# A change to a kernel

A Trainium2 kernel in raw Bass. Each change is traced through the code before it is run; then its result is given, and at the end why.

## The inputs

From the reference program:

~~~python
kernel_name = 'mk_adaln_d1_jaxref_r8_c58ec4'
~~~

The reference program's inputs, by name, type and shape:

~~~text
L0_attn_x: float32 [8, 512, 128]
L0_attn_wq: float32 [1024, 128]
L0_attn_wk: float32 [1024, 128]
L0_attn_wv: float32 [1024, 128]
L0_attn_wo: float32 [128, 1024]
L0_ffn_g_shared: float32 [128]
L0_ffn_W1_s: float32 [2, 128, 512]
L0_ffn_b1_s: float32 [2, 512]
L0_ffn_W2_s: float32 [2, 512, 128]
L0_ffn_b2_s: float32 [2, 128]
L0_ffn_g_routed: float32 [128]
L0_ffn_W1_r: float32 [8, 128, 512]
L0_ffn_b1_r: float32 [8, 512]
L0_ffn_W2_r: float32 [8, 512, 128]
L0_ffn_b2_r: float32 [8, 128]
L0_ffn_centroids: float32 [128, 8]
L0_c: float32 [8, 128]
L0_wmod: float32 [128, 768]
~~~

## The kernel

This version passes the check below. Parts that the changes do not touch are left out, as marked.

~~~python
from contextlib import ExitStack
import concourse.bass as bass
from concourse import mybir
F32 = mybir.dt.float32
F32R = mybir.dt.float32r
ACT = mybir.ActivationFunctionType
ALU = mybir.AluOpType
AX = mybir.AxisListType
ds = bass.ds
P = 128
BATCH, SEQ, C = 8, 512, 128
HEADS, DH = 16, 64
CHUNKS = HEADS
GT = SEQ // HEADS
NPOS = GT * CHUNKS
QUADS = BATCH * SEQ // P
GQ = P // GT
QB = SEQ // P
IT = NPOS // P
KQ = GQ * IT
PAIR = 2
KN = PAIR * KQ
GN = PAIR * GQ
E_S, E_R, HID = 2, 8, 512
E = E_S + E_R
HT = HID // P
EPS_LN = 1e-5
EPS_RMS = float(2.0 ** -23)
NEG = -1.0
TOPK = 2
RING_S, RING_T, RING_P = 2, 2, 4
STEPS = QUADS // PAIR
T_LAG = 3
QK_AT, V_AT = (0, 4, 8, 12), (2, 5, 9, 11)
Y_AT = (13, 15)
PV_LAG = 10
FN, PN = 4 * PAIR, GN // 2
RING_G, RING_O = 4, 3
class Count:
    def __init__(self, eng, n):
        self.eng, self.n = eng, n
    def __call__(self, sem, per, count):
        if isinstance(self.n, int):
            if self.n * per + count > 0:
                self.eng.wait_ge(sem, self.n * per + count)
        else:
            self.eng.wait_ge(sem, self.n * per + count)
def chain(eng, sem):
    seen = [0]
    def link(ins):
        seen[0] += 1
        ins.then_inc(sem, 1)
        eng.wait_ge(sem, seen[0])
    return link
def prepare(nc, t, dram):
    with ExitStack() as ctx:
        sem = lambda name: ctx.enter_context(nc.semaphore(name))
        sb = lambda name, shape, dt=F32: ctx.enter_context(nc.sbuf_tensor(name, shape, dt))
# ... lines 59 to 61 left out
        modB_copied, var_ready, std_ready, z_ready, zT_done, hT_ready = map(
            sem, ("modB_copied", "var_ready", "std_ready", "z_ready", "zT_done", "hT_ready"))
# ... lines 64 to 69 left out
        pmod = ctx.enter_context(nc.psum_tensor("pmod", [P, 2, 512], F32))
        pT = ctx.enter_context(nc.psum_tensor("pT", [P, 2, 512], F32))
        pm = ctx.enter_context(nc.psum_tensor("pm", [P, 2, BATCH], F32))
        block = ctx.enter_context(nc.Block())
        @block.sync
        def _(sp):
            sp.dma_start(cT[:], dram["cT"]).then_inc(loaded_c, 16)
            sp.dma_start(wmod[:], dram["wmod"]).then_inc(loaded_c, 16)
            sp.dma_start(t["x"][:], dram["x"].rearrange("(q p) c -> p q c", p=P)).then_inc(loaded_x, 16)
            for name in ("wq", "wk", "wv", "wo"):
                sp.dma_start(t[name][:], dram[name + "T"]).then_inc(loaded_w, 16)
            sp.wait_ge(loaded_w, 4 * 16)
            sp.wait_ge(loaded_x, 16)
        @block.gpsimd
        def _(pool):
            link = chain(pool, pchain)
            link(pool.memset(t["ident"][:], 0.0))
            pool.affine_select(out=t["ident"][:], in_=t["ident"][:], compare_op=ALU.not_equal, fill=1.0,
                               base=0, pattern=[[-1, P]], channel_multiplier=1).then_inc(ident_ready, 1)
            link(pool.memset(t["hT"][:, QUADS:QUADS + 2, :], 0.0))
        @block.scalar
        def _(act):
            act.wait_ge(loaded_c, 32)
            act.activation(ec[:], cT[:], ACT.Exp, scale=NEG).then_inc(exp_c, 1)
            for b in range(BATCH):
                act.wait_ge(modB_done, b + 1)
                act.activation(t["modB"][:, :, b, :], pmod[:, b % 2, :].rearrange("p (k c) -> p k c", c=C),
                               ACT.Copy).then_inc(modB_copied, 1)
            act.wait_ge(var_ready, 1)
            act.activation(t["rstd"][:], t["var"][:], ACT.Sqrt).then_inc(std_ready, 1)
        @block.tensor
        def _(pe):
            pe.wait_ge(silu_ready, 1)
            for k in range(2):
                mm = pe.matmul(pm[:, k, :], wmod[:, k * C:(k + 1) * C], sc[:], start=True, stop=True)
            mm.then_inc(modT_done, 1)
            pe.wait_ge(silu_ready, 2)
            for b in range(BATCH):
                if b >= 2:
                    pe.wait_ge(modB_copied, b - 1)
                pe.matmul(pmod[:, b % 2, :], scB[:, b, :], wmod[:, 2 * C:6 * C], start=True,
                          stop=True).then_inc(modB_done, 1)
            pe.wait_ge(ident_ready, 1)
            for b in range(BATCH):
                pe.wait_ge(z_ready, b + 1)
                if b >= 2:
                    pe.wait_ge(hT_ready, b - 1)
                for q in range(QB):
                    mm = pe.transpose(pT[:, b % 2, q * P:(q + 1) * P], z[:, b % 2, q, :], t["ident"][:])
                mm.then_inc(zT_done, 1)
        @block.vector
        def _(dve):
            link = chain(dve, dchain)
            dve.wait_ge(exp_c, 1)
            link(dve.tensor_scalar(ec[:], ec[:], 1.0, None, ALU.add))
            link(dve.reciprocal(ec[:], ec[:]))
            dve.tensor_tensor(sc[:], ec[:], cT[:], ALU.mult).then_inc(silu_ready, 1)
            dve.wait_ge(silu_ready, 1)
            dve.tensor_copy(scB[:], sc[:].unsqueeze(2).to_broadcast([P, BATCH, P])).then_inc(silu_ready, 1)
            dve.wait_ge(loaded_x, 16)
            layernorm_stats(dve, link, t)
            dve.tensor_scalar(t["var"][:], t["var"][:], EPS_LN, None, ALU.add).then_inc(var_ready, 1)
            dve.wait_ge(modT_done, 1)
            link(dve.tensor_copy(t["saT"][:], pm[:, 0, :]))
            link(dve.tensor_scalar(t["caT"][:], pm[:, 1, :], 1.0, None, ALU.add))
            dve.wait_ge(std_ready, 1)
            link(dve.reciprocal(t["rstd"][:], t["rstd"][:]))
            for b in range(BATCH + 1):
                if b < BATCH:
                    if b >= 2:
                        dve.wait_ge(zT_done, b - 1)
                    for q in range(QB):
                        k = b * QB + q
                        ins = dve.tensor_scalar(z[:, b % 2, q, :], t["x"][:, k, :], t["mean"][:, k:k + 1],
                                                t["rstd"][:, k:k + 1], ALU.subtract, ALU.mult)
                    ins.then_inc(z_ready, 1)
                if b >= 1:
                    dve.wait_ge(zT_done, b)
                    dve.tensor_scalar(t["hT"][:, (b - 1) * QB:b * QB, :].rearrange("p q c -> p (q c)"),
                                      pT[:, (b - 1) % 2, :], t["caT"][:, b - 1:b], t["saT"][:, b - 1:b],
                                      ALU.mult, ALU.add).then_inc(hT_ready, 1)
            dve.wait_ge(loaded_w, 4 * 16)
            link(dve.tensor_scalar(t["wq"][:], t["wq"][:], float(DH) ** -0.5, None, ALU.mult))
            dve.wait_ge(modB_copied, BATCH)
            for k in (0, 3):
                g = t["modB"][:, k, :, :]
                link(dve.tensor_scalar(gsign[:], g, 0.0, 2.0, ALU.is_ge, ALU.mult))
                link(dve.tensor_scalar(gsign[:], gsign[:], -1.0, None, ALU.add))
                link(dve.tensor_tensor(g, g, gsign[:], ALU.mult))
                link(dve.tensor_scalar(g, g, 0.25, None, ALU.max))
                link(dve.tensor_tensor(g, g, gsign[:], ALU.mult))
            link(dve.tensor_scalar(t["modB"][:, 2, :, :], t["modB"][:, 2, :, :], 1.0, None, ALU.add))
def layernorm_stats(dve, link, t):
    st = t["stats"]
    for q in range(QUADS):
        ins = dve.bn_stats(st[:, q, :], t["x"][:, q, :])
    link(ins)
    me, m2e, mo, m2o = (st[:, :, k] for k in (1, 2, 4, 5))
    link(dve.tensor_tensor(t["mean"][:], me, mo, ALU.add))
    link(dve.tensor_tensor(t["var"][:], me, mo, ALU.subtract))
    link(dve.tensor_scalar(t["mean"][:], t["mean"][:], 0.5, None, ALU.mult))
    link(dve.scalar_tensor_tensor(out=t["var"][:], in0=t["var"][:], scalar=C / 4.0, in1=t["var"][:],
                                  op0=ALU.mult, op1=ALU.mult))
    link(dve.tensor_tensor(t["var"][:], t["var"][:], m2e, ALU.add))
    link(dve.tensor_tensor(t["var"][:], t["var"][:], m2o, ALU.add))
    link(dve.tensor_scalar(t["var"][:], t["var"][:], 1.0 / C, None, ALU.mult))
def attend(nc, t):
    with ExitStack() as ctx:
        sem = lambda name: ctx.enter_context(nc.semaphore(name))
        sb = lambda name, shape, dt=F32: ctx.enter_context(nc.sbuf_tensor(name, shape, dt))
        psum = lambda name, n: ctx.enter_context(nc.psum_tensor(name, [P, n, 512], F32))
# ... lines 181 to 188 left out
        Q = sb("Q", [P, 2, GQ, NPOS], F32R)
        KH = sb("KH", [P, 2, GQ, NPOS], F32R)
        KL = sb("KL", [P, 2, GQ, NPOS], F32R)
        V = sb("V", [P, 2, GQ, IT, DH])
        prob = sb("prob", [P, RING_P, NPOS])
        PT = sb("PT", [P, GQ, IT, NPOS])
        O = sb("O", [P, CHUNKS // 2, P])
# ... lines 196 to 199 left out
        hT, ident = t["hT"], t["ident"]
        HALF = (slice(0, DH), slice(DH, P))
        def within(n, per, index):
            return not isinstance(n, int) or 0 <= n * per + index < STEPS * per
        def fill_of(k):
            return 4 * (k // KQ + 1) + QK_AT.index(k % KQ)
# ... lines 206 to 279 left out
        def by_group(rows):
            return ps_qk[rows, 0, :].rearrange("p (c g t) -> p c g t", c=4, g=GQ)
        def into_groups(buf, rows, par, half, odd):
            v = buf[rows, par, :, :].rearrange("p g (c o t) -> p o c g t", o=2, t=GT)
            return v[:, odd, 4 * half:4 * half + 4]
# ... lines 285 to 388 left out
        block = ctx.enter_context(nc.Block())
        @block.sync
        def _(sp):
            copy_keys(sp, -1, 1)
            with sp.Fori(0, STEPS) as n:
                for quad in range(PAIR):
                    copy_keys(sp, n, quad)
            sp.wait_ge(k_copied, 64 * (QUADS + 1))
        @block.tensor
        def _(pe):
            for k in range(KQ, KN):
                project(pe, -1, k)
            steps(pe, pe_tile)
            for k in range(KQ + 1):
                pe_tile(pe, STEPS, k)
        @block.scalar
        def _(act):
            for k in range(KQ, KN):
                act_project(act, -1, k)
            steps(act, act_tile)
            for k in range(KQ + 1):
                act_tile(act, STEPS, k)
        @block.vector
        def _(dve):
            for k in range(KQ, KN):
                dve_project(dve, -1, k)
            steps(dve, dve_tile)
            for k in range(KQ + 1):
                dve_tile(dve, STEPS, k)
        @block.gpsimd
        def _(pool):
            for quad in range(2):
                pool.tensor_copy(hq[:, quad, :], hT[:, quad, :]).then_inc(hq_ready, 1)
            steps(pool, pool_tile)
def route(nc, t, dram):
    with ExitStack() as ctx:
        sem = lambda name: ctx.enter_context(nc.semaphore(name))
        sb = lambda name, shape, dt=F32: ctx.enter_context(nc.sbuf_tensor(name, shape, dt))
        (w1_loaded, w_loaded, lower_ready, var_ready, std_ready, u_ready, ms_ready, mse_ready, rms_ready, un_ready,
         tr_done, uT_ready, unT_ready, logit_done, logit_ready, expl) = map(
            sem, ("w1_loaded", "w_loaded", "lower_ready", "var_ready2", "std_ready2", "u_ready", "ms_ready", "mse_ready",
# ... lines 430 to 433 left out
        un = sb("un", [P, 2, QB, C])
# ... lines 435 to 437 left out
        lower = sb("lower", [P, E_R, E_R])
        gt_, eq = sb("gt_", [P, QUADS, E_R, E_R]), sb("eq", [P, QUADS, E_R, E_R])
        rank, ssum = sb("rank", [P, QUADS, E_R]), sb("ssum", [P, QUADS])
        p_u = ctx.enter_context(nc.psum_tensor("p_u", [P, 2, 512], F32))
        p_n = ctx.enter_context(nc.psum_tensor("p_n", [P, 2, 512], F32))
        p_l = ctx.enter_context(nc.psum_tensor("p_l", [P, 2, 512], F32))
        block = ctx.enter_context(nc.Block())
        x, y = t["x"], t["hT"]
        @block.sync
        def _(sp):
            for name in ("cent", "g2"):
                sp.dma_start(t[name][:], dram[name]).then_inc(w_loaded, 16)
            for e in range(E_S):
                sp.dma_start(t["w1"][:, e, :], dram["w1s"][e]).then_inc(w1_loaded, 16)
                sp.dma_start(t["w2"][:, e, :, :], dram["w2s"][e].rearrange("(h p) c -> p h c", p=P)).then_inc(w_loaded, 16)
            for e in range(E_R):
                sp.dma_start(t["w1"][:, E_S + e, :], dram["w1r"][e]).then_inc(w1_loaded, 16)
                sp.dma_start(t["w2"][:, E_S + e, :, :], dram["w2r"][e].rearrange("(h p) c -> p h c", p=P)).then_inc(w_loaded, 16)
            sp.dma_start(t["b1"][:, 0:E_S * HT], dram["b1s"]).then_inc(w_loaded, 16)
            sp.dma_start(t["b1"][:, E_S * HT:], dram["b1r"]).then_inc(w_loaded, 16)
            sp.dma_start(t["b2"][0:E_S, :], dram["b2s"]).then_inc(w_loaded, 16)
            sp.dma_start(t["b2"][E_S:E, :], dram["b2r"]).then_inc(w_loaded, 16)
            sp.wait_ge(w_loaded, 16 * (6 + E))
        @block.gpsimd
        def _(pool):
            link = chain(pool, pchain)
            link(pool.memset(lower[:], 1.0))
            pool.affine_select(out=lower[:], in_=lower[:], compare_op=ALU.is_gt, fill=0.0, base=0,
                               pattern=[[1, E_R], [-1, E_R]], channel_multiplier=0).then_inc(lower_ready, 1)
        @block.scalar
        def _(act):
            act.wait_ge(var_ready, 1)
            act.activation(t["rstd"][:], t["var"][:], ACT.Sqrt).then_inc(std_ready, 1)
            for k in range(QUADS):
                if k % QB == 0:
                    act.wait_ge(u_ready, k // QB + 1)
                if k >= 2:
                    act.wait_ge(ms_ready, k - 1)
                act.activation(sq[:, k % 2, :], t["u"][:, k, :], ACT.Square, accum_out=ms[:, k:k + 1]).then_inc(ms_ready, 1)
            act.wait_ge(mse_ready, 1)
            act.activation(rr[:], rr[:], ACT.Sqrt).then_inc(rms_ready, 1)
            for b in range(BATCH + 1):
                if b < BATCH:
                    act.wait_ge(tr_done, b + 1)
                    if b >= 2:
                        act.wait_ge(logit_done, b - 1)
                    act.activation(uT[:, b % 2, :], p_u[:, b % 2, :], ACT.Copy).then_inc(uT_ready, 1)
                if b >= 1:
                    act.wait_ge(logit_done, b)
                    act.activation(logit[:, (b - 1) * QB:b * QB, :],
                                   p_l[:, (b - 1) % 2, 0:QB * E_R].rearrange("p (q e) -> p q e", e=E_R),
                                   ACT.Copy).then_inc(logit_ready, 1)
            act.wait_ge(logit_ready, BATCH)
            act.activation(logit[:], logit[:], ACT.Exp, scale=NEG).then_inc(expl, 1)
        @block.tensor
        def _(pe):
            pe.wait_ge(w_loaded, 16 * (6 + E))
            for b in range(BATCH + 1):
                if b < BATCH:
                    pe.wait_ge(un_ready, b + 1)
                    if b >= 2:
                        pe.wait_ge(uT_ready, b - 1)
                        pe.wait_ge(unT_ready, b - 1)
                    for q in range(QB):
                        pe.transpose(p_u[:, b % 2, q * P:(q + 1) * P], t["u"][:, b * QB + q, :], t["ident"][:])
                        mm = pe.transpose(p_n[:, b % 2, q * P:(q + 1) * P], un[:, b % 2, q, :], t["ident"][:])
                    mm.then_inc(tr_done, 1)
                if b >= 1:
                    pe.wait_ge(uT_ready, b)
                    if b >= 3:
                        pe.wait_ge(logit_ready, b - 2)
                    for q in range(QB):
                        mm = pe.matmul(p_l[:, (b - 1) % 2, q * E_R:(q + 1) * E_R], uT[:, (b - 1) % 2, q * P:(q + 1) * P],
                                       t["cent"][:], start=True, stop=True)
                    mm.then_inc(logit_done, 1)
        @block.vector
        def _(dve):
            link = chain(dve, dchain)
            def spread(k, b):
                return t["modB"][:, k, b, :].unsqueeze(1).to_broadcast([P, QB, C])
# ... lines 518 to 524 left out
            link(ins)
            layernorm_stats(dve, link, t)
            dve.tensor_scalar(t["var"][:], t["var"][:], EPS_LN, None, ALU.add).then_inc(var_ready, 1)
            dve.wait_ge(std_ready, 1)
            link(dve.reciprocal(t["rstd"][:], t["rstd"][:]))
            for b in range(BATCH):
# ... lines 531 to 541 left out
            for b in range(BATCH + 1):
                if b < BATCH:
                    if b >= 2:
                        dve.wait_ge(tr_done, b - 1)
                    for k in range(b * QB, (b + 1) * QB):
                        ins = dve.tensor_scalar(un[:, b % 2, k % QB, :], t["u"][:, k, :], rr[:, k:k + 1], None, ALU.mult)
                    ins.then_inc(un_ready, 1)
                if b >= 1:
                    dve.wait_ge(tr_done, b)
                    dve.tensor_copy(t["unT"][:, (b - 1) * 512:b * 512], p_n[:, (b - 1) % 2, :]).then_inc(unT_ready, 1)
            dve.wait_ge(w1_loaded, 16 * E)
            dve.wait_ge(w_loaded, 16 * (6 + E))
            link(dve.tensor_scalar(t["w1"][:, 0:E_S, :], t["w1"][:, 0:E_S, :], t["g2"][:, 0:1], None, ALU.mult))
            link(dve.tensor_scalar(t["w1"][:, E_S:E, :], t["w1"][:, E_S:E, :], t["g2"][:, 1:2], None, ALU.mult))
# ... lines 556 to 573 left out
            link(dve.memset(t["gate"][:, :, 0:E_S], 1.0))
            link(dve.tensor_tensor(t["gate"][:, :, E_S:E], rank[:], ssum[:].unsqueeze(2).to_broadcast([P, QUADS, E_R]),
                                   ALU.mult))
def mix(nc, t, dram):
    with ExitStack() as ctx:
        sem = lambda name: ctx.enter_context(nc.semaphore(name))
        sb = lambda name, shape, dt=F32: ctx.enter_context(nc.sbuf_tensor(name, shape, dt))
        h_done, g_ready, w2_done, out_taken, gq_ready, gT_done, gT_ready, acc_ready, res_ready, stored = map(
            sem, ("h_done", "g_ready", "w2_done", "out_taken", "gq_ready", "gT_done", "gT_ready", "acc_ready",
                  "res_ready", "stored"))
        G = sb("G", [P, RING_G, 512])
        acc = sb("acc", [P, QB, C])
        res = sb("res", [P, QB, C])
        gq = sb("gq", [P, QB, E])
        gT = sb("gT", [E, QB, P])
        p_h = ctx.enter_context(nc.psum_tensor("p_h", [P, RING_G, 512], F32))
        p_o = ctx.enter_context(nc.psum_tensor("p_o", [P, RING_O, 512], F32))
        p_g = ctx.enter_context(nc.psum_tensor("p_g", [P, 512], F32))
        block = ctx.enter_context(nc.Block())
        units = [(e, h) for e in range(E) for h in range(HT)]
        U = len(units)
        SUMS = 1 + E_R
        sum_of = lambda e: max(0, e - E_S + 1)
        closes = lambda u: units[u][1] == HT - 1 and units[u][0] >= E_S - 1
        @block.gpsimd
        def _(pool):
            with pool.Fori(0, BATCH) as b:
                pool.wait_ge(gT_done, b + 1)
                pool.tensor_copy(gq[:], t["gate"][:, ds(b * QB, QB), :]).then_inc(gq_ready, 1)
        @block.tensor
        def _(pe):
            pe.sem_inc(w2_done, RING_G)
            pe.sem_inc(gT_done, 1)
            with pe.Fori(0, BATCH) as b:
                pe.wait_ge(gq_ready, b + 1)
                for q in range(QB):
                    mm = pe.transpose(p_g[0:E, q * P:(q + 1) * P], gq[:, q, :], t["ident"][:])
                mm.then_inc(gT_done, 1)
                def second(u):
                    e, h = units[u]
                    s = sum_of(e)
                    first = h == 0 and e in (0, *range(E_S, E))
                    if first:
                        pe.wait_ge(out_taken, b * SUMS + s + 1)
                    if u == 0:
                        pe.wait_ge(gT_ready, b + 1)
                        for q in range(QB):
                            pe.matmul(p_o[:, s % RING_O, q * P:(q + 1) * P], gT[:, q, :], t["b2"][:], start=(q == 0),
                                      stop=False, skip_group_check=True)
                    pe.wait_ge(g_ready, b * U + u + 1)
                    for q in range(QB):
                        mm = pe.matmul(p_o[:, s % RING_O, q * P:(q + 1) * P], G[:, u % RING_G, q * P:(q + 1) * P],
                                       t["w2"][:, e, h, :], start=(first and q == 0 and u > 0), stop=closes(u),
                                       skip_group_check=True)
                    mm.then_inc(w2_done, 1)
                for u in range(U + 1):
                    if u < U:
                        e, h = units[u]
                        pe.matmul(p_h[:, u % RING_G, :], t["w1"][:, e, h * P:(h + 1) * P],
                                  t["unT"][:, ds(b * 512, 512)], start=True, stop=True).then_inc(h_done, 1)
                    if u >= 1:
                        second(u - 1)
        @block.scalar
        def _(act):
            with act.Fori(0, BATCH) as b:
                for u in range(U):
                    act.wait_ge(w2_done, b * U + u + 1)
                    act.wait_ge(h_done, b * U + u + 1)
                    act.activation(G[:, u % RING_G, :], p_h[:, u % RING_G, :], ACT.Gelu,
                                   bias=t["b1"][:, u:u + 1]).then_inc(g_ready, 1)
        @block.vector
        def _(dve):
            dve.sem_inc(out_taken, RING_O)
            with dve.Fori(0, BATCH) as b:
                dve.wait_ge(gT_done, b + 2)
                dve.tensor_copy(gT[:].rearrange("e q p -> e (q p)"), p_g[0:E, :]).then_inc(gT_ready, 1)
                for s in range(SUMS):
                    last = (E_S + s) * HT
                    if s:
                        dve.wait_ge(acc_ready, b * SUMS + s)
                    dve.wait_ge(w2_done, b * U + last + RING_G)
                    bank = p_o[:, s % RING_O, :].rearrange("p (q c) -> p q c", c=C)
                    if s == 0:
                        ins = dve.tensor_tensor(acc[:], bank, t["u"][:, ds(b * QB, QB), :], ALU.add)
                    else:
                        for q in range(QB):
                            gate = t["gate"][:].rearrange("p q e -> p (q e)")[:, ds(b * (QB * E) + q * E + E_S + s - 1, 1)]
                            ins = dve.scalar_tensor_tensor(out=acc[:, q, :], in0=bank[:, q, :], scalar=gate,
                                                           in1=acc[:, q, :], op0=ALU.mult, op1=ALU.add)
                    ins.then_inc(acc_ready, 1)
                    dve.wait_ge(acc_ready, b * SUMS + s + 1)
                    dve.sem_inc(out_taken, 1)
                dve.wait_ge(stored, b * 16 + 16)
                dve.tensor_tensor(res[:], acc[:], t["modB"][:, 3, ds(b, 1), :].to_broadcast([P, QB, C]),
                                  ALU.mult).then_inc(res_ready, 1)
                dve.wait_ge(res_ready, b * 2 + 1)
                dve.tensor_tensor(res[:], res[:], t["x"][:, ds(b * QB, QB), :], ALU.add).then_inc(res_ready, 1)
        @block.sync
        def _(sp):
            sp.sem_inc(stored, 16)
            out = dram["out"].rearrange("(b q p) c -> b p q c", q=QB, p=P)
            with sp.Fori(0, BATCH) as b:
                sp.wait_ge(res_ready, b * 2 + 2)
                sp.dma_start(out[ds(b, 1)].rearrange("b p q c -> (b p) q c"), res[:]).then_inc(stored, 16)
            sp.wait_ge(stored, 16 * (BATCH + 1))
def program(nc, dram):
    with ExitStack() as ctx:
        t = {}
        def keep(name, shape, dt=F32):
            t[name] = ctx.enter_context(nc.sbuf_tensor("t_" + name, shape, dt))
# ... lines 684 to 692 left out
        with ExitStack() as first:
            for name in ("wq", "wk", "wv", "wo"):
                t[name] = first.enter_context(nc.sbuf_tensor("t_" + name, [P, CHUNKS * DH], F32))
# ... lines 696 to 698 left out
        keep("unT", [P, QUADS * P])
        keep("w1", [P, E, HID])
        keep("w2", [P, E, HT, C])
        keep("b1", [P, E * HT])
        keep("b2", [E, C])
        keep("cent", [P, E_R])
        keep("g2", [P, 2])
        keep("gate", [P, QUADS, E])
        route(nc, t, dram)
        mix(nc, t, dram)
def kernel(L0_attn_x, L0_attn_wq, L0_attn_wk, L0_attn_wv, L0_attn_wo, L0_ffn_g_shared, L0_ffn_W1_s, L0_ffn_b1_s,
           L0_ffn_W2_s, L0_ffn_b2_s, L0_ffn_g_routed, L0_ffn_W1_r, L0_ffn_b1_r, L0_ffn_W2_r, L0_ffn_b2_r,
           L0_ffn_centroids, L0_c, L0_wmod):
    import numpy as np
    import concourse.bacc as bacc
    from concourse.bass_utils import run_bass_kernel_spmd
    a = lambda v: np.asarray(v)
    arrays = {
        "x": a(L0_attn_x).reshape(BATCH * SEQ, C),
        "wqT": a(L0_attn_wq).T, "wkT": a(L0_attn_wk).T, "wvT": a(L0_attn_wv).T,
        "woT": a(L0_attn_wo).T.reshape(CHUNKS // 2, P, C).transpose(1, 0, 2).reshape(P, CHUNKS // 2 * C),
        "cT": a(L0_c).T, "wmod": a(L0_wmod),
        "g2": np.stack([a(L0_ffn_g_shared), a(L0_ffn_g_routed)], axis=1),
        "w1s": a(L0_ffn_W1_s), "w2s": a(L0_ffn_W2_s), "w1r": a(L0_ffn_W1_r), "w2r": a(L0_ffn_W2_r),
        "b1s": a(L0_ffn_b1_s).reshape(E_S * HT, P).T, "b1r": a(L0_ffn_b1_r).reshape(E_R * HT, P).T,
        "b2s": a(L0_ffn_b2_s), "b2r": a(L0_ffn_b2_r), "cent": a(L0_ffn_centroids),
    }
    arrays = {k + "_dram": np.ascontiguousarray(v) for k, v in arrays.items()}
    nc = bacc.Bacc("TRN2", target_bir_lowering=False, num_devices=1)
    dram = {k[:-5]: nc.dram_tensor(k, v.shape, F32, kind="ExternalInput").ap() for k, v in arrays.items()}
    dram["out"] = nc.dram_tensor("out_dram", (BATCH * SEQ, C), F32, kind="ExternalOutput").ap()
    program(nc, dram)
    r = run_bass_kernel_spmd(nc, [arrays], core_ids=[0])
    return r.results[0]["out_dram"].reshape(BATCH, SEQ, C)
~~~

## The check

Each version is built for the chip and then run in the instruction-level simulator with its race detector on. The run must end, and the outputs must be finite and agree with the reference within bounds. A version can fail by a data race, a semaphore race, a deadlock, NaN or inf, wrong values, a read of memory that it has not written, or a refusal by the build. The simulator fills memory that was never written with NaN and refuses most reads of bytes that still belong to an earlier tile.

## Change 1, to the kernel above

~~~diff
--- before.py
+++ after.py
@@ -3,6 +3,7 @@
 from concourse import mybir
 F32 = mybir.dt.float32
 F32R = mybir.dt.float32r
+BF16 = mybir.dt.bfloat16
 ACT = mybir.ActivationFunctionType
 ALU = mybir.AluOpType
 AX = mybir.AxisListType
@@ -35,7 +36,8 @@
 Y_AT = (13, 15)
 PV_LAG = 10
 FN, PN = 4 * PAIR, GN // 2
-RING_G, RING_O = 4, 3
+RING_H, RING_G, RING_Y, RING_W = 2, 4, 3, 4
+W2_LAG, Y_LAG, SEL, BACK = 2, 3, 2, 8
 class Count:
     def __init__(self, eng, n):
         self.eng, self.n = eng, n
@@ -424,9 +426,9 @@
     with ExitStack() as ctx:
         sem = lambda name: ctx.enter_context(nc.semaphore(name))
         sb = lambda name, shape, dt=F32: ctx.enter_context(nc.sbuf_tensor(name, shape, dt))
-        (w1_loaded, w_loaded, lower_ready, var_ready, std_ready, u_ready, ms_ready, mse_ready, rms_ready, un_ready,
+        (small_loaded, y_used, x_ready, unT_hi, lower_ready, var_ready, std_ready, u_ready, ms_ready, mse_ready, rms_ready, un_ready,
          tr_done, uT_ready, unT_ready, logit_done, logit_ready, expl) = map(
-            sem, ("w1_loaded", "w_loaded", "lower_ready", "var_ready2", "std_ready2", "u_ready", "ms_ready", "mse_ready",
+            sem, ("small_loaded", "y_used", "x_ready", "unT_hi", "lower_ready", "var_ready2", "std_ready2", "u_ready", "ms_ready", "mse_ready",
                   "rms_ready", "un_ready", "tr_done", "uT_ready", "unT_ready", "logit_done", "logit_ready", "expl"))
         dchain, pchain = sem("dve_chain_c"), sem("pool_chain_c")
         z = sb("z2", [P, 2, QB, C])
@@ -435,8 +437,9 @@
         ms, rr = sb("ms", [P, QUADS]), sb("rr", [P, QUADS])
         uT = sb("uT", [P, 2, 512])
         logit = sb("logit", [P, QUADS, E_R])
-        lower = sb("lower", [P, E_R, E_R])
-        gt_, eq = sb("gt_", [P, QUADS, E_R, E_R]), sb("eq", [P, QUADS, E_R, E_R])
+        lower = sb("lower", [P, E_R, E_R], BF16)
+        gt_, eq = sb("gt_", [P, QUADS, E_R, E_R], BF16), sb("eq", [P, QUADS, E_R, E_R], BF16)
+        gu = sb("gu", [P, QB, C])
         rank, ssum = sb("rank", [P, QUADS, E_R]), sb("ssum", [P, QUADS])
         p_u = ctx.enter_context(nc.psum_tensor("p_u", [P, 2, 512], F32))
         p_n = ctx.enter_context(nc.psum_tensor("p_n", [P, 2, 512], F32))
@@ -445,25 +448,27 @@
         x, y = t["x"], t["hT"]
         @block.sync
         def _(sp):
-            for name in ("cent", "g2"):
-                sp.dma_start(t[name][:], dram[name]).then_inc(w_loaded, 16)
-            for e in range(E_S):
-                sp.dma_start(t["w1"][:, e, :], dram["w1s"][e]).then_inc(w1_loaded, 16)
-                sp.dma_start(t["w2"][:, e, :, :], dram["w2s"][e].rearrange("(h p) c -> p h c", p=P)).then_inc(w_loaded, 16)
-            for e in range(E_R):
-                sp.dma_start(t["w1"][:, E_S + e, :], dram["w1r"][e]).then_inc(w1_loaded, 16)
-                sp.dma_start(t["w2"][:, E_S + e, :, :], dram["w2r"][e].rearrange("(h p) c -> p h c", p=P)).then_inc(w_loaded, 16)
-            sp.dma_start(t["b1"][:, 0:E_S * HT], dram["b1s"]).then_inc(w_loaded, 16)
-            sp.dma_start(t["b1"][:, E_S * HT:], dram["b1r"]).then_inc(w_loaded, 16)
-            sp.dma_start(t["b2"][0:E_S, :], dram["b2s"]).then_inc(w_loaded, 16)
-            sp.dma_start(t["b2"][E_S:E, :], dram["b2r"]).then_inc(w_loaded, 16)
-            sp.wait_ge(w_loaded, 16 * (6 + E))
+            for name in ("cent", "g2", "b1", "b2T"):
+                sp.dma_start(t[name][:], dram[name]).then_inc(small_loaded, 16)
+            sp.wait_ge(y_used, 1)
+            for e in range(RING_W):
+                load_expert(sp, t, dram, e)
+            sp.wait_ge(small_loaded, 4 * 16)
         @block.gpsimd
         def _(pool):
             link = chain(pool, pchain)
             link(pool.memset(lower[:], 1.0))
             pool.affine_select(out=lower[:], in_=lower[:], compare_op=ALU.is_gt, fill=0.0, base=0,
                                pattern=[[1, E_R], [-1, E_R]], channel_multiplier=0).then_inc(lower_ready, 1)
+            for b in range(BATCH):
+                sl = slice(b * QB, (b + 1) * QB)
+                pool.wait_ge(u_ready, b + 1)
+                if b:
+                    pool.wait_ge(x_ready, 2 * b)
+                gb = t["modB"][:, 3, b, :].unsqueeze(1).to_broadcast([P, QB, C])
+                pool.tensor_tensor(gu[:], t["u"][:, sl, :], gb, ALU.mult).then_inc(x_ready, 1)
+                pool.wait_ge(x_ready, 2 * b + 1)
+                pool.tensor_tensor(x[:, sl, :], x[:, sl, :], gu[:], ALU.add).then_inc(x_ready, 1)
         @block.scalar
         def _(act):
             act.wait_ge(var_ready, 1)
@@ -481,6 +486,7 @@
                     act.wait_ge(tr_done, b + 1)
                     if b >= 2:
                         act.wait_ge(logit_done, b - 1)
+                    act.activation(t["unH"][:, b * 512:(b + 1) * 512], p_n[:, b % 2, :], ACT.Copy).then_inc(unT_hi, 1)
                     act.activation(uT[:, b % 2, :], p_u[:, b % 2, :], ACT.Copy).then_inc(uT_ready, 1)
                 if b >= 1:
                     act.wait_ge(logit_done, b)
@@ -491,7 +497,7 @@
             act.activation(logit[:], logit[:], ACT.Exp, scale=NEG).then_inc(expl, 1)
         @block.tensor
         def _(pe):
-            pe.wait_ge(w_loaded, 16 * (6 + E))
+            pe.wait_ge(small_loaded, 4 * 16)
             for b in range(BATCH + 1):
                 if b < BATCH:
                     pe.wait_ge(un_ready, b + 1)
@@ -522,7 +528,8 @@
             for b in range(BATCH):
                 sl = slice(b * QB, (b + 1) * QB)
                 ins = dve.tensor_tensor(x[:, sl, :], x[:, sl, :], y[:, sl, :], ALU.add)
-            link(ins)
+            ins.then_inc(y_used, 1)
+            dve.wait_ge(y_used, 1)
             layernorm_stats(dve, link, t)
             dve.tensor_scalar(t["var"][:], t["var"][:], EPS_LN, None, ALU.add).then_inc(var_ready, 1)
             dve.wait_ge(std_ready, 1)
@@ -547,12 +554,10 @@
                         ins = dve.tensor_scalar(un[:, b % 2, k % QB, :], t["u"][:, k, :], rr[:, k:k + 1], None, ALU.mult)
                     ins.then_inc(un_ready, 1)
                 if b >= 1:
-                    dve.wait_ge(tr_done, b)
-                    dve.tensor_copy(t["unT"][:, (b - 1) * 512:b * 512], p_n[:, (b - 1) % 2, :]).then_inc(unT_ready, 1)
-            dve.wait_ge(w1_loaded, 16 * E)
-            dve.wait_ge(w_loaded, 16 * (6 + E))
-            link(dve.tensor_scalar(t["w1"][:, 0:E_S, :], t["w1"][:, 0:E_S, :], t["g2"][:, 0:1], None, ALU.mult))
-            link(dve.tensor_scalar(t["w1"][:, E_S:E, :], t["w1"][:, E_S:E, :], t["g2"][:, 1:2], None, ALU.mult))
+                    dve.wait_ge(unT_hi, b)
+                    cols = slice((b - 1) * 512, b * 512)
+                    dve.tensor_tensor(t["unL"][:, cols], p_n[:, (b - 1) % 2, :], t["unH"][:, cols],
+                                      ALU.subtract).then_inc(unT_ready, 1)
             dve.wait_ge(expl, 1)
             score = logit
             link(dve.tensor_scalar(score[:], score[:], 1.0, None, ALU.add))
@@ -571,111 +576,236 @@
             link(dve.tensor_reduce(rank[:], gt_[:], AX.X, ALU.add))
             link(dve.scalar_tensor_tensor(out=rank[:], in0=rank[:], scalar=TOPK - 0.5, in1=score[:], op0=ALU.is_lt,
                                           op1=ALU.mult))
-            link(dve.memset(t["gate"][:, :, 0:E_S], 1.0))
-            link(dve.tensor_tensor(t["gate"][:, :, E_S:E], rank[:], ssum[:].unsqueeze(2).to_broadcast([P, QUADS, E_R]),
+            link(dve.memset(t["gate"][:, QUADS:QUADS + QB, :], 0.0))
+            link(dve.tensor_tensor(t["gate"][:, 0:QUADS, :], rank[:], ssum[:].unsqueeze(2).to_broadcast([P, QUADS, E_R]),
                                    ALU.mult))
+def load_expert(sp, t, dram, e):
+    w1, w2, i = (dram["w1s"], dram["w2s"], e) if e < E_S else (dram["w1r"], dram["w2r"], e - E_S)
+    raw = t["hT"][:].rearrange("p q c -> p (q c)")[:, 2 * (e % RING_W) * HID:2 * (e % RING_W + 1) * HID]
+    sp.dma_start(raw[:, 0:HID], w1[i]).then_inc(t["w_loaded"][e % RING_W], 16)
+    sp.dma_start(raw[:, HID:].rearrange("p (h c) -> p h c", h=HT), w2[i].rearrange("(h p) c -> p h c", p=P)
+                 ).then_inc(t["w_loaded"][e % RING_W], 16)
 def mix(nc, t, dram):
     with ExitStack() as ctx:
         sem = lambda name: ctx.enter_context(nc.semaphore(name))
         sb = lambda name, shape, dt=F32: ctx.enter_context(nc.sbuf_tensor(name, shape, dt))
-        h_done, g_ready, w2_done, out_taken, gq_ready, gT_done, gT_ready, acc_ready, res_ready, stored = map(
-            sem, ("h_done", "g_ready", "w2_done", "out_taken", "gq_ready", "gT_done", "gT_ready", "acc_ready",
-                  "res_ready", "stored"))
-        G = sb("G", [P, RING_G, 512])
-        acc = sb("acc", [P, QB, C])
+        h_done, g_ready, g_hi, g_lo, w2_done = map(sem, ("h_done", "g_ready", "g_hi", "g_lo", "w2_done"))
+        y_gated, acc_done, gate_done, gate_out = sem("y_gated"), sem("acc_done"), sem("gate_done"), sem("gate_out")
+        gq_ready, gT_done, gT_hi, gT_lo, back_done, res_ready, stored = map(
+            sem, ("gq_ready", "gT_done", "gT_hi", "gT_lo", "back_done", "res_ready", "stored"))
+        w_scaled, w_hi, w_lo, sel_ready = sem("w_scaled"), sem("w_hi"), sem("w_lo"), sem("sel_ready")
+        GH, GL = sb("GH", [P, RING_G, 512], F32R), sb("GL", [P, RING_G, 512], F32R)
         res = sb("res", [P, QB, C])
-        gq = sb("gq", [P, QB, E])
-        gT = sb("gT", [E, QB, P])
-        p_h = ctx.enter_context(nc.psum_tensor("p_h", [P, RING_G, 512], F32))
-        p_o = ctx.enter_context(nc.psum_tensor("p_o", [P, RING_O, 512], F32))
-        p_g = ctx.enter_context(nc.psum_tensor("p_g", [P, 512], F32))
-        block = ctx.enter_context(nc.Block())
+        gq = sb("gq", [P, QB, E_R])
+        gT = sb("gT", [P, 512], F32R)
+        sel = sb("sel", [P, E_R, P], F32R)
+        LOW = 32
+        room = t["u"][:].rearrange("p q c -> p (q c)").rearrange("p (k n) -> p k n", n=512)
+        G, acc, part = room[:, 0:RING_G, :], room[:, RING_G, :], room[:, RING_G + 1:RING_G + 4, :]
+        psum = lambda name, n: ctx.enter_context(nc.psum_tensor(name, [P, n, 512], F32))
+        p_h, p_y, p_g, p_t = psum("p_h", RING_H), psum("p_y", RING_Y), psum("p_g", 2), psum("p_t", 1)
+        raw = t["hT"][:].rearrange("p q c -> p (q c)")
         units = [(e, h) for e in range(E) for h in range(HT)]
         U = len(units)
         SUMS = 1 + E_R
         sum_of = lambda e: max(0, e - E_S + 1)
-        closes = lambda u: units[u][1] == HT - 1 and units[u][0] >= E_S - 1
+        end_of = lambda s: (E_S + s) * HT - 1
+        def within(n, per, index):
+            return not isinstance(n, int) or 0 <= n * per + index < BATCH * per
+        def raw_of(e):
+            w = raw[:, 2 * (e % RING_W) * HID:2 * (e % RING_W + 1) * HID]
+            return w[:, 0:HID], w[:, HID:]
+        def sum_at(u, lag):
+            v = u - lag
+            for s in range(SUMS):
+                for back in (0, 1):
+                    if end_of(s) - back * U == v:
+                        return s - back * SUMS
+            return None
+        def pe_unit(pe, n, u):
+            cnt = Count(pe, n)
+            if within(n, U, u):
+                e, h = units[u]
+                if isinstance(n, int) and n == 0 and h == 0:
+                    pe.wait_ge(w_lo, 2 * (e + 1))
+                cnt(g_ready, U, u - RING_H + 1)
+                w = slice(h * P, (h + 1) * P)
+                for w1, un in (("w1H", "unH"), ("w1H", "unL"), ("w1L", "unH")):
+                    mm = pe.matmul(p_h[:, u % RING_H, :], t[w1][:, e, w], t[un][:, ds(n * 512, 512)],
+                                   start=(w1 == "w1H" and un == "unH"), stop=(w1 == "w1L"))
+                mm.then_inc(h_done, 1)
+                if u == 1:
+                    cnt(gq_ready, 1, 1)
+                    cnt(res_ready, 2, -2)
+                    for q in range(QB):
+                        mm = pe.transpose(p_t[0:E_R, 0, q * P:(q + 1) * P], gq[:, q, :], t["ident"][:])
+                    mm.then_inc(gT_done, 1)
+                s = sum_of(e)
+                if s and u == end_of(s) - SEL:
+                    if s == 1:
+                        cnt(gT_lo, 1, 1)
+                        if isinstance(n, int) and n == 0:
+                            pe.wait_ge(sel_ready, 2)
+                    cnt(gate_out, E_R, s - 2)
+                    pe.matmul(p_g[:, s % 2, :], sel[:, s - 1, :], gT[:], start=True, stop=True).then_inc(gate_done, 1)
+            v = u - W2_LAG
+            if within(n, U, v):
+                e, h = units[v % U]
+                s = sum_of(e)
+                first = (e, h) == (0, 0) or (s and h == 0)
+                closes = v % U == end_of(s)
+                if first:
+                    cnt(y_gated, SUMS, s - RING_Y + 1 if v >= 0 else s - SUMS - RING_Y + 1)
+                cnt(g_lo, U, v + 1)
+                for i, (w2, g) in enumerate((("w2H", GH), ("w2H", GL), ("w2L", GH))):
+                    mm = pe.matmul(p_y[:, s % RING_Y, :], t[w2][:, e, h * P:(h + 1) * P], g[:, v % RING_G, :],
+                                   start=bool(first and i == 0), stop=bool(closes and i == 2))
+                mm.then_inc(w2_done, 1)
+            if u == BACK and within(n, 1, -1):
+                cnt(acc_done, E_R, 0)
+                cnt(gT_lo, 1, 1 if within(n, U, u) else 0)
+                for q in range(QB):
+                    mm = pe.transpose(p_t[:, 0, q * P:(q + 1) * P], acc[:, q * P:(q + 1) * P], t["ident"][:])
+                mm.then_inc(back_done, 1)
+        def act_weights(act, e):
+            act.wait_ge(w_scaled, e + 1)
+            act.activation(t["w1H"][:, e, :], raw_of(e)[0], ACT.Copy).then_inc(w_hi, 1)
+            act.wait_ge(t["w_loaded"][e % RING_W], 32 * (e // RING_W + 1))
+            act.activation(t["w2H"][:, e, :], raw_of(e)[1], ACT.Copy).then_inc(w_hi, 1)
+        def act_unit(act, n, u):
+            cnt = Count(act, n)
+            if within(n, U, u):
+                cnt(h_done, U, u + 1)
+                cnt(g_lo, U, u - RING_G + 1)
+                act.activation(G[:, u % RING_G, :], p_h[:, u % RING_H, :], ACT.Gelu,
+                               bias=t["b1"][:, u:u + 1]).then_inc(g_ready, 1)
+                cnt(w2_done, U, u - RING_G + 1)
+                cnt(g_ready, U, u + 1)
+                act.activation(GH[:, u % RING_G, :], G[:, u % RING_G, :], ACT.Copy).then_inc(g_hi, 1)
+                if u == 2:
+                    cnt(gT_done, 1, 1)
+                    cnt(gate_done, E_R, 0)
+                    if isinstance(n, int) and n == 0:
+                        act.wait_ge(sel_ready, 1)
+                    act.activation(gT[0:E_R, :], p_t[0:E_R, 0, :], ACT.Copy).then_inc(gT_hi, 1)
+        def dve_weights(dve, e):
+            for k, (hi, lo) in enumerate((("w1H", "w1L"), ("w2H", "w2L"))):
+                dve.wait_ge(w_hi, 2 * e + k + 1)
+                dve.tensor_tensor(t[lo][:, e, :], raw_of(e)[k], t[hi][:, e, :], ALU.subtract).then_inc(w_lo, 1)
+        def part_free(cnt, si):
+            before = si - 3
+            block, s = before // SUMS, before % SUMS
+            cnt(acc_done, E_R, block * E_R + max(s, 1))
+        def dve_unit(dve, n, u):
+            cnt = Count(dve, n)
+            if within(n, U, u):
+                cnt(g_hi, U, u + 1)
+                dve.tensor_tensor(GL[:, u % RING_G, :], G[:, u % RING_G, :], GH[:, u % RING_G, :],
+                                  ALU.subtract).then_inc(g_lo, 1)
+                if u == 3:
+                    cnt(gT_hi, 1, 1)
+                    dve.tensor_tensor(gT[LOW:LOW + E_R, :], p_t[0:E_R, 0, :], gT[0:E_R, :],
+                                      ALU.subtract).then_inc(gT_lo, 1)
+            si = sum_at(u, Y_LAG - 1)
+            if si is not None and si % SUMS and within(n, SUMS, si):
+                s = si % SUMS
+                i = s - (0 if si > 0 else E_R)
+                cnt(gate_done, E_R, i)
+                part_free(cnt, si)
+                dve.tensor_copy(part[:, s % 3, :], p_g[:, s % 2, :]).then_inc(gate_out, 1)
+            si = sum_at(u, Y_LAG)
+            if si is not None and within(n, SUMS, si):
+                s = si % SUMS
+                cnt(w2_done, U, end_of(s) + 1 - (U if si < 0 else 0))
+                out, y = part[:, s % 3, :], p_y[:, s % RING_Y, :]
+                if s == 0:
+                    part_free(cnt, si)
+                    ins = dve.tensor_scalar(out, y, t["b2T"][:, 0:1], t["b2T"][:, 1:2], ALU.add, ALU.add)
+                else:
+                    cnt(gate_out, E_R, s - (0 if si > 0 else E_R))
+                    ins = dve.scalar_tensor_tensor(out=out, in0=y, scalar=t["b2T"][:, E_S + s - 1:E_S + s],
+                                                   in1=out, op0=ALU.add, op1=ALU.mult)
+                ins.then_inc(y_gated, 1)
+            if u == BACK + 1 and within(n, 1, -1):
+                cnt(back_done, 1, 0)
+                cnt(stored, 16, -16)
+                dve.tensor_tensor(res[:], p_t[:, 0, :].rearrange("p (q c) -> p q c", c=C),
+                                  t["modB"][:, 3, ds(n - 1, 1), :].to_broadcast([P, QB, C]), ALU.mult
+                                  ).then_inc(res_ready, 1)
+                cnt(res_ready, 2, -1)
+                dve.tensor_tensor(res[:], res[:], t["x"][:, ds((n - 1) * QB, QB), :], ALU.add).then_inc(res_ready, 1)
+        def pool_block(pool, n):
+            cnt = Count(pool, n)
+            for s in range(1, SUMS):
+                if s == 4:
+                    cnt(gT_done, 1, 1)
+                    pool.tensor_copy(gq[:], t["gate"][:, ds((n + 1) * QB, QB), :]).then_inc(gq_ready, 1)
+                cnt(y_gated, SUMS, s + 1)
+                if s == 1:
+                    cnt(back_done, 1, 0)
+                else:
+                    cnt(acc_done, E_R, s - 1)
+                first = part[:, 0, :] if s == 1 else acc
+                pool.tensor_tensor(acc, first, part[:, s % 3, :], ALU.add).then_inc(acc_done, 1)
+        block = ctx.enter_context(nc.Block())
         @block.gpsimd
         def _(pool):
-            with pool.Fori(0, BATCH) as b:
-                pool.wait_ge(gT_done, b + 1)
-                pool.tensor_copy(gq[:], t["gate"][:, ds(b * QB, QB), :]).then_inc(gq_ready, 1)
+            for e in range(E):
+                pool.wait_ge(t["w_loaded"][e % RING_W], 32 * (e // RING_W + 1))
+                k = 0 if e < E_S else 1
+                pool.tensor_scalar(raw_of(e)[0], raw_of(e)[0], t["g2"][:, k:k + 1], 1.0, ALU.mult,
+                                   ALU.mult).then_inc(w_scaled, 1)
+                if e == 0:
+                    pool.tensor_copy(gq[:], t["gate"][:, 0:QB, :]).then_inc(gq_ready, 1)
+            pool_block(pool, 0)
+            with pool.Fori(1, BATCH) as n:
+                pool_block(pool, n)
         @block.tensor
         def _(pe):
-            pe.sem_inc(w2_done, RING_G)
-            pe.sem_inc(gT_done, 1)
-            with pe.Fori(0, BATCH) as b:
-                pe.wait_ge(gq_ready, b + 1)
-                for q in range(QB):
-                    mm = pe.transpose(p_g[0:E, q * P:(q + 1) * P], gq[:, q, :], t["ident"][:])
-                mm.then_inc(gT_done, 1)
-                def second(u):
-                    e, h = units[u]
-                    s = sum_of(e)
-                    first = h == 0 and e in (0, *range(E_S, E))
-                    if first:
-                        pe.wait_ge(out_taken, b * SUMS + s + 1)
-                    if u == 0:
-                        pe.wait_ge(gT_ready, b + 1)
-                        for q in range(QB):
-                            pe.matmul(p_o[:, s % RING_O, q * P:(q + 1) * P], gT[:, q, :], t["b2"][:], start=(q == 0),
-                                      stop=False, skip_group_check=True)
-                    pe.wait_ge(g_ready, b * U + u + 1)
-                    for q in range(QB):
-                        mm = pe.matmul(p_o[:, s % RING_O, q * P:(q + 1) * P], G[:, u % RING_G, q * P:(q + 1) * P],
-                                       t["w2"][:, e, h, :], start=(first and q == 0 and u > 0), stop=closes(u),
-                                       skip_group_check=True)
-                    mm.then_inc(w2_done, 1)
-                for u in range(U + 1):
-                    if u < U:
-                        e, h = units[u]
-                        pe.matmul(p_h[:, u % RING_G, :], t["w1"][:, e, h * P:(h + 1) * P],
-                                  t["unT"][:, ds(b * 512, 512)], start=True, stop=True).then_inc(h_done, 1)
-                    if u >= 1:
-                        second(u - 1)
+            for u in range(U):
+                pe_unit(pe, 0, u)
+            with pe.Fori(1, BATCH) as n:
+                for u in range(U):
+                    pe_unit(pe, n, u)
+            for u in range(BACK + 1):
+                pe_unit(pe, BATCH, u)
         @block.scalar
         def _(act):
-            with act.Fori(0, BATCH) as b:
+            act_weights(act, 0)
+            for u in range(U):
+                if u % HT == 1 and u // HT + 1 < E:
+                    act_weights(act, u // HT + 1)
+                act_unit(act, 0, u)
+            with act.Fori(1, BATCH) as n:
                 for u in range(U):
-                    act.wait_ge(w2_done, b * U + u + 1)
-                    act.wait_ge(h_done, b * U + u + 1)
-                    act.activation(G[:, u % RING_G, :], p_h[:, u % RING_G, :], ACT.Gelu,
-                                   bias=t["b1"][:, u:u + 1]).then_inc(g_ready, 1)
+                    act_unit(act, n, u)
         @block.vector
         def _(dve):
-            dve.sem_inc(out_taken, RING_O)
-            with dve.Fori(0, BATCH) as b:
-                dve.wait_ge(gT_done, b + 2)
-                dve.tensor_copy(gT[:].rearrange("e q p -> e (q p)"), p_g[0:E, :]).then_inc(gT_ready, 1)
-                for s in range(SUMS):
-                    last = (E_S + s) * HT
-                    if s:
-                        dve.wait_ge(acc_ready, b * SUMS + s)
-                    dve.wait_ge(w2_done, b * U + last + RING_G)
-                    bank = p_o[:, s % RING_O, :].rearrange("p (q c) -> p q c", c=C)
-                    if s == 0:
-                        ins = dve.tensor_tensor(acc[:], bank, t["u"][:, ds(b * QB, QB), :], ALU.add)
-                    else:
-                        for q in range(QB):
-                            gate = t["gate"][:].rearrange("p q e -> p (q e)")[:, ds(b * (QB * E) + q * E + E_S + s - 1, 1)]
-                            ins = dve.scalar_tensor_tensor(out=acc[:, q, :], in0=bank[:, q, :], scalar=gate,
-                                                           in1=acc[:, q, :], op0=ALU.mult, op1=ALU.add)
-                    ins.then_inc(acc_ready, 1)
-                    dve.wait_ge(acc_ready, b * SUMS + s + 1)
-                    dve.sem_inc(out_taken, 1)
-                dve.wait_ge(stored, b * 16 + 16)
-                dve.tensor_tensor(res[:], acc[:], t["modB"][:, 3, ds(b, 1), :].to_broadcast([P, QB, C]),
-                                  ALU.mult).then_inc(res_ready, 1)
-                dve.wait_ge(res_ready, b * 2 + 1)
-                dve.tensor_tensor(res[:], res[:], t["x"][:, ds(b * QB, QB), :], ALU.add).then_inc(res_ready, 1)
+            dve_weights(dve, 0)
+            dve.tensor_scalar(gT[:].rearrange("p (q c) -> p q c", q=QB), t["ident"][:].unsqueeze(1).to_broadcast([P, QB, P]),
+                              0.0, None, ALU.mult).then_inc(sel_ready, 1)
+            dve.tensor_tensor(sel[:], t["ident"][:, 0:E_R].unsqueeze(2).to_broadcast([P, E_R, P]),
+                              t["ident"][:, LOW:LOW + E_R].unsqueeze(2).to_broadcast([P, E_R, P]),
+                              ALU.add).then_inc(sel_ready, 1)
+            for u in range(U):
+                if u % HT == 1 and u // HT + 1 < E:
+                    dve_weights(dve, u // HT + 1)
+                dve_unit(dve, 0, u)
+            with dve.Fori(1, BATCH) as n:
+                for u in range(U):
+                    dve_unit(dve, n, u)
+            for u in range(BACK + 2):
+                dve_unit(dve, BATCH, u)
         @block.sync
         def _(sp):
-            sp.sem_inc(stored, 16)
+            for e in range(RING_W, E):
+                sp.wait_ge(w_lo, 2 * (e - RING_W + 1))
+                load_expert(sp, t, dram, e)
             out = dram["out"].rearrange("(b q p) c -> b p q c", q=QB, p=P)
             with sp.Fori(0, BATCH) as b:
                 sp.wait_ge(res_ready, b * 2 + 2)
                 sp.dma_start(out[ds(b, 1)].rearrange("b p q c -> (b p) q c"), res[:]).then_inc(stored, 16)
-            sp.wait_ge(stored, 16 * (BATCH + 1))
+            sp.wait_ge(stored, 16 * BATCH)
 def program(nc, dram):
     with ExitStack() as ctx:
         t = {}
@@ -696,14 +826,16 @@
             prepare(nc, t, dram)
             attend(nc, t)
         keep("u", [P, QUADS, C])
-        keep("unT", [P, QUADS * P])
-        keep("w1", [P, E, HID])
-        keep("w2", [P, E, HT, C])
+        for name in ("unH", "unL"):
+            keep(name, [P, QUADS * P], F32R)
+        for name in ("w1H", "w1L", "w2H", "w2L"):
+            keep(name, [P, E, HID], F32R)
         keep("b1", [P, E * HT])
-        keep("b2", [E, C])
+        keep("b2T", [P, E])
         keep("cent", [P, E_R])
         keep("g2", [P, 2])
-        keep("gate", [P, QUADS, E])
+        keep("gate", [P, QUADS + QB, E_R])
+        t["w_loaded"] = [ctx.enter_context(nc.semaphore("w_loaded%d" % i)) for i in range(RING_W)]
         route(nc, t, dram)
         mix(nc, t, dram)
 def kernel(L0_attn_x, L0_attn_wq, L0_attn_wk, L0_attn_wv, L0_attn_wo, L0_ffn_g_shared, L0_ffn_W1_s, L0_ffn_b1_s,
@@ -720,8 +852,8 @@
         "cT": a(L0_c).T, "wmod": a(L0_wmod),
         "g2": np.stack([a(L0_ffn_g_shared), a(L0_ffn_g_routed)], axis=1),
         "w1s": a(L0_ffn_W1_s), "w2s": a(L0_ffn_W2_s), "w1r": a(L0_ffn_W1_r), "w2r": a(L0_ffn_W2_r),
-        "b1s": a(L0_ffn_b1_s).reshape(E_S * HT, P).T, "b1r": a(L0_ffn_b1_r).reshape(E_R * HT, P).T,
-        "b2s": a(L0_ffn_b2_s), "b2r": a(L0_ffn_b2_r), "cent": a(L0_ffn_centroids),
+        "b1": np.concatenate([a(L0_ffn_b1_s), a(L0_ffn_b1_r)]).reshape(E * HT, P).T,
+        "b2T": np.concatenate([a(L0_ffn_b2_s), a(L0_ffn_b2_r)]).T, "cent": a(L0_ffn_centroids),
     }
     arrays = {k + "_dram": np.ascontiguousarray(v) for k, v in arrays.items()}
     nc = bacc.Bacc("TRN2", target_bir_lowering=False, num_devices=1)
~~~

### Trace

1. Hunks in order.
   - Constants: `BF16`, `RING_H`=2, `RING_G`=4, `RING_Y`=3, `RING_W`=4, lags 2 and 3, `SEL`=2, `BACK`=8.
   - `route` declarations: `small_loaded`, `y_used`, `x_ready`, `unT_hi`; `lower`, `gt_`, `eq` become bf16; `gu` is added.
   - `route` sync: four small loads, then experts 0..3 into `hT` after `y_used`.
   - `route` Pool: `x += u * modB[3]`.
   - `route` ACT/DVE: `unH` copied from `p_n`, `unL` by subtraction; `w1` scaling is removed; `gate` becomes 36 x 8.
   - `mix`: rewritten with F32R high/low splits, `room` over `u`, banks `p_h` 2, `p_y` 3, `p_g` 2, `p_t` 1.
   - `program` and `kernel`: new tensors, four `w_loaded` semaphores, `b1` and `b2T` arrays.

2. Does it fit? Per partition in bytes: `x` 16384, `hT` 17408, `modB` 16384, `u` 16384, `unH`/`unL` 32768, four weight tensors 4*20480 = 81920, small ones (`ident`, statistics, `gate` 1152, `b1` and so on) about 3120. Sum 184368. Route locals: `z2`, `un`, `uT`, `gt_`, `eq` at 4096 each = 20480, `gu` 2048, `sq` 1024 if shaped as its uses suggest, `logit` and `rank` 2048, the rest 512: 26112. The total is 210480, against about 212992 usable in the Trainium skill on SBUF. Mix locals: 16384+2048+128+2048+4096 = 24704, total 209072. Some declarations in `program` and `route` are left out, so a thin risk stays. PSUM in `mix` is 2+3+2+1 = 8 banks, exactly full.

3. May the DMAs overwrite `hT` in `route`? `y_used` rises on the last `x + y` on DVE, and the printed route code reads `y` no later. Experts 0..3 fill columns 0..4095 of 4352. They may still be in flight when the block ends, but every reader in `mix` sits behind `w_loaded[...] >= 32`, and those semaphores belong to `program`. Both DMAs of an expert add 16 and the wait asks for all 32, so no partial count suffices.

4. Pool changes `x` while DVE works: is an old value needed? Batch b is touched after `u_ready >= b+1`; `u` of that batch derives from `x`, and other batches are disjoint. `gu` is reused after `x_ready >= 2b`, its read by the previous add. The Pool read-after-write waits on 2b+1.

5. `p_n` has two readers. ACT copies to `unH`; DVE waits `unT_hi >= b`, then subtracts. PE rewrites the bank after `unT_ready >= b-1`. ACT's copy at b needs only `tr_done` b+1 and, for b >= 2, `logit_done` b-1, which PE produces in its earlier iteration. No cycle.

6. Weight ring. Pool scales raw `w1` (`w_scaled`), ACT copies both halves (`w_hi` 2e+1, 2e+2), DVE subtracts (`w_lo`), and SP reloads expert e after `w_lo >= 2*(e-3)`. Expert 4 waits for 2, expert 9 for 12. Does Pool's loop over all ten experts before `pool_block` deadlock? `w_lo` 12 comes from `dve_weights(5)`, before unit 17. DVE first needs Pool's sums in `part_free` for si=3 at u=21 (`acc_done >= 1`). At si=0,1,2 the counts are -2, -1 and 0, so no wait. No cycle forms. PE waits `w_lo >= 2(e+1)` at each first h of block 0.

7. Hidden ring. PE at u writes `p_h[u%2]` after `g_ready >= 40n+u-1`, so Gelu u-2 is done. ACT rewrites `G[u%4]` after `g_lo >= 40n+u-3` and `GH` after `w2_done >= 40n+u-3`. DVE's `GL` write follows `g_hi`, which inherits that `w2_done` wait. ACT's own G read follows `g_ready >= u+1`. At v=-2, slot -2%4=2 equals 38%4.

8. Accumulation groups. For `p_h` the order is H/H start, H/L, L/H stop. `p_y[s%3]` starts at (0,0) or h=0 of each routed expert; s=0 stays open over e=1 and closes at v=7. The bank waits for `y_gated >= 9n+s-2`, so sum s-3 was read. Nine sums keep the modulo across blocks. Each group has a bank to itself, so the zero-region rule of the PSUM page is met.

9. Gates. `sel[p,s]` is 1 at p=s and p=32+s; `gT` is zeroed whole by DVE before ACT (`sel_ready >= 1`) and PE (2) use it. Rows 0..7 hold the high part, 32..39 the low; every other row is zero, so the K=128 product reads written data. ACT rewrites `gT` only after `gate_done >= 8n`. `p_g[s%2]`: index 8n+s-1 waits `gate_out >= 8n+s-2`; s=8 then s=1 still alternate. The low subtraction's two inputs, PSUM and SBUF, both start at partition 0.

10. `part` slots. s=3 needs `acc_done >= 8n+1`, and add 1 consumes slots 0 and 1. s=8 in the next block: si=-1, before=-4, block -1, s=5, count 8(n-1)+5: right. DVE's multiply waits `gate_out`, Pool's add waits `y_gated >= 9n+s+1`.

11. `p_t` is shared by two uses. At u=1 PE waits `res_ready >= 2n-2`, both results of block n-2 done, its data read. At u=8 the back transpose waits `gT_lo >= n+1` and `acc_done >= 8n`. Pool's first add of block n overwrites `acc` after `back_done >= n`. DVE at u=9 waits `stored >= 16n-16`. Tail n=8: `within(8,1,-1)` holds, `gT_lo >= 8`, PE runs to u=8 and DVE to u=9, while v=-2,-1 finish units 38 and 39.

12. Is `gq` fed? `gq_ready` is 1 from the preamble and n+2 after block n; PE asks n+1. Pool waits `gT_done >= n+1` before rewriting. At n=7 it reads gate rows 32..35, zeroed by the memset.

13. Values. `[c, token]` from w2 as lhsT matches per-partition `b2T`; s=0 adds both shared biases, s>=1 gives (y+b2)*gate. The transposed sum times `modB[3]`, plus `x` that already holds `u*modB[3]`, equals the old expression. `b1` keeps index 4e+h. bf16 comparison masks hold 0 or 1 exactly as far as printed, and the rank reduces into fp32. High/low products drop only the low-low term.

14. Weighing. No unordered access or cycle appeared. The riskiest access is the reuse of `p_t` between gate and back transposes, closed by `cnt(res_ready, 2, -2)` and `cnt(gT_lo, 1, ...)`. Remaining doubt: about 2.5 KB of spare SBUF and builder rules on F32R. The forecast is a pass.

Verdict before the run: it passes the check (chance of passing: 82 in 100).

### Result

The version passed the check.

## Why change 1 passed

A near version failed with a semaphore race:

~~~text
SemaphoreRace: Pool (I-3498) waits for semaphore $137 w_loaded >= 32, which can be met by SP (I-2950) (incremented it to 16), SP (I-2951) (incremented it to 32) and also by SP (I-2956) (incremented it to 112), SP (I-2957) (incremented it to 128): on hardware the wait may pass after either.
~~~

From that version to this one (the hunks that bear on the fault; 3 others are left out):

~~~diff
--- before.py
+++ after.py
@@ -577,12 +577,13 @@
             link(dve.scalar_tensor_tensor(out=rank[:], in0=rank[:], scalar=TOPK - 0.5, in1=score[:], op0=ALU.is_lt,
                                           op1=ALU.mult))
-            link(dve.tensor_tensor(t["gate"][:], rank[:], ssum[:].unsqueeze(2).to_broadcast([P, QUADS, E_R]),
+            link(dve.memset(t["gate"][:, QUADS:QUADS + QB, :], 0.0))
+            link(dve.tensor_tensor(t["gate"][:, 0:QUADS, :], rank[:], ssum[:].unsqueeze(2).to_broadcast([P, QUADS, E_R]),
                                    ALU.mult))
 def load_expert(sp, t, dram, e):
     w1, w2, i = (dram["w1s"], dram["w2s"], e) if e < E_S else (dram["w1r"], dram["w2r"], e - E_S)
     raw = t["hT"][:].rearrange("p q c -> p (q c)")[:, 2 * (e % RING_W) * HID:2 * (e % RING_W + 1) * HID]
-    sp.dma_start(raw[:, 0:HID], w1[i]).then_inc(t["w_loaded"], 16)
+    sp.dma_start(raw[:, 0:HID], w1[i]).then_inc(t["w_loaded"][e % RING_W], 16)
     sp.dma_start(raw[:, HID:].rearrange("p (h c) -> p h c", h=HT), w2[i].rearrange("(h p) c -> p h c", p=P)
-                 ).then_inc(t["w_loaded"], 16)
+                 ).then_inc(t["w_loaded"][e % RING_W], 16)
 def mix(nc, t, dram):
     with ExitStack() as ctx:
@@ -670,5 +671,5 @@
             act.wait_ge(w_scaled, e + 1)
             act.activation(t["w1H"][:, e, :], raw_of(e)[0], ACT.Copy).then_inc(w_hi, 1)
-            act.wait_ge(t["w_loaded"], 32 * (e + 1))
+            act.wait_ge(t["w_loaded"][e % RING_W], 32 * (e // RING_W + 1))
             act.activation(t["w2H"][:, e, :], raw_of(e)[1], ACT.Copy).then_inc(w_hi, 1)
         def act_unit(act, n, u):
@@ -732,22 +735,22 @@
                 cnt(res_ready, 2, -1)
                 dve.tensor_tensor(res[:], res[:], t["x"][:, ds((n - 1) * QB, QB), :], ALU.add).then_inc(res_ready, 1)
-        def pool_step(pool, n):
+        def pool_block(pool, n):
             cnt = Count(pool, n)
-            if within(n, 1, 0):
-                cnt(gT_done, 1, 0)
-                pool.tensor_copy(gq[:], t["gate"][:, ds(n * QB, QB), :]).then_inc(gq_ready, 1)
-                for s in range(1, SUMS):
-                    cnt(y_gated, SUMS, s + 1)
-                    if s == 1:
-                        cnt(back_done, 1, 0)
-                        pool.tensor_tensor(acc, part[:, 0, :], part[:, 1, :], ALU.add).then_inc(acc_done, 1)
-                    else:
-                        cnt(acc_done, E_R, s - 1)
-                        pool.tensor_tensor(acc, acc, part[:, s % 3, :], ALU.add).then_inc(acc_done, 1)
+            for s in range(1, SUMS):
+                if s == 4:
+                    cnt(gT_done, 1, 1)
+                    pool.tensor_copy(gq[:], t["gate"][:, ds((n + 1) * QB, QB), :]).then_inc(gq_ready, 1)
+                cnt(y_gated, SUMS, s + 1)
+                if s == 1:
+                    cnt(back_done, 1, 0)
+                else:
+                    cnt(acc_done, E_R, s - 1)
+                first = part[:, 0, :] if s == 1 else acc
+                pool.tensor_tensor(acc, first, part[:, s % 3, :], ALU.add).then_inc(acc_done, 1)
         block = ctx.enter_context(nc.Block())
         @block.gpsimd
         def _(pool):
             for e in range(E):
-                pool.wait_ge(t["w_loaded"], 32 * (e + 1))
+                pool.wait_ge(t["w_loaded"][e % RING_W], 32 * (e // RING_W + 1))
                 k = 0 if e < E_S else 1
                 pool.tensor_scalar(raw_of(e)[0], raw_of(e)[0], t["g2"][:, k:k + 1], 1.0, ALU.mult,
@@ -837,6 +835,6 @@
         keep("cent", [P, E_R])
         keep("g2", [P, 2])
-        keep("gate", [P, QUADS, E_R])
-        t["w_loaded"] = ctx.enter_context(nc.semaphore("w_loaded"))
+        keep("gate", [P, QUADS + QB, E_R])
+        t["w_loaded"] = [ctx.enter_context(nc.semaphore("w_loaded%d" % i)) for i in range(RING_W)]
         route(nc, t, dram)
         mix(nc, t, dram)
~~~

The easiest place to break is the count that guards the weight ring. `route` issues experts 0 to 3, eight DMAs, with no wait between them. The near version put all of them on one `w_loaded`. Its message names Pool's wait for 32, which the increments to 16 and 32 can meet, and also those to 112 and 128. By issue order and totals the latter are likely expert 3's two DMAs. Pool could then scale expert 0's `w1` before it landed.

This version gives each ring slot its own semaphore: `then_inc(t["w_loaded"][e % RING_W], 16)`, with waits for `32 * (e // RING_W + 1)`. Only an expert's own two DMAs can fill its 32. Reuse is ordered too: SP issues expert e after `sp.wait_ge(w_lo, 2 * (e - RING_W + 1))`. That subtraction follows `w_hi`. ACT's second `w_hi` copy follows the full count of the slot, so expert 4 starts slot 0 from a settled 32 and ends at 64. Expert 8 likewise goes from 64 to 96.

The deciding rule is behind the message: no increment that a wait did not count may be able to meet it, unless that increment is ordered after the wait or after the increments that the wait counted. The Trainium skill's DMA page agrees. Engines finish independently, so DMAs in flight on one semaphore can fill a wait early, and each in-flight slot needs its own.

The trace in hindsight. The forecast was right. Steps 3 and 6 hold the deciding facts: step 3 requires all 32 of an expert's increments, and step 6 has SP reload only after `w_lo`, with 2 for expert 4 and 12 for expert 9. Neither asks whether another expert's DMAs could supply the 32, which is what the per-slot semaphores prevent. Step 14 ranked `p_t` as riskiest instead.

The totals 210480 and 209072 recount correctly, but step 2 assumed the shape of `sq`, and steps 3 and 13 partly rest on left-out `route` lines. The pass settles the doubts about SBUF space and the F32R builder rules for this build. It settles nothing about the chip, where this version was not run.

To carry over. When a change prefetches several ring slots by DMA with no wait between them, check that each slot has its own semaphore, or that no increment that a wait did not count can meet that wait, and that a slot's next DMAs are ordered after a wait for its full previous count.
